# A change to a kernel

A Trainium2 kernel in raw Bass. Each change is traced through the code before it is run; then its result is given, and at the end why.

## The inputs

From the reference program:

~~~python
kernel_name = 'mk_dlrm_tower_d1_rec_r8_1f0086'
~~~

The reference program's inputs, by name, type and shape:

~~~text
r_bottom_output: float32 [2048, 128]
ids: int32 [2048, 26]
tbl_0: float32 [1000, 128]
tbl_1: float32 [1250, 128]
tbl_2: float32 [1250, 128]
tbl_3: float32 [1250, 128]
tbl_4: float32 [1250, 128]
tbl_5: float32 [1250, 128]
tbl_6: float32 [12500, 128]
tbl_7: float32 [1250, 128]
tbl_8: float32 [12500, 128]
tbl_9: float32 [12500, 128]
tbl_10: float32 [125000, 128]
tbl_11: float32 [12500, 128]
tbl_12: float32 [1250, 128]
tbl_13: float32 [1250, 128]
tbl_14: float32 [1250, 128]
tbl_15: float32 [12500, 128]
tbl_16: float32 [1250, 128]
tbl_17: float32 [12500, 128]
tbl_18: float32 [12500, 128]
tbl_19: float32 [1250, 128]
tbl_20: float32 [1000, 128]
tbl_21: float32 [1000, 128]
tbl_22: float32 [12500, 128]
tbl_23: float32 [1250, 128]
tbl_24: float32 [1250, 128]
tbl_25: float32 [1000, 128]
W_top1: float32 [479, 512]
b_top1: float32 [512]
W_top2: float32 [512, 256]
b_top2: float32 [256]
W_top3: float32 [256, 1]
~~~

## The kernel

This version passes the check below. Lines that stand in the diff are not repeated here, as marked.

~~~python
import concourse.bass as bass
from concourse import mybir
from contextlib import ExitStack
BATCH = 2048
D = 128
N_TABLES = 26
N_FEAT = N_TABLES + 1
P = 128
TILES = BATCH // P
PAIR = 2
STEPS = TILES // PAIR
MB = PAIR * P
ROWS_PER_BLOCK = 125
ONE_HOT = {1: 1250, 2: 1250, 3: 1250, 4: 1250, 5: 1250, 0: 1000, 20: 1000, 21: 1000, 25: 1000}
OH = list(ONE_HOT)
# ... lines 16 to 29 stand in the diff
ROWS_PER_K = 9
KT = N_FEAT // ROWS_PER_K
KP = ROWS_PER_K * HALF
# ... lines 33 to 73 stand in the diff
    ALU = mybir.AluOpType
    ctx = ExitStack()
    with ctx:
        def sb(name, shape, dt=fp32):
            return ctx.enter_context(nc.sbuf_tensor(name, shape, dt))
        def ps(name, shape):
            return ctx.enter_context(nc.psum_tensor(name, shape, fp32))
        def sem(name):
            return ctx.enter_context(nc.semaphore(name))
        NG = len(GATHERED)
        ids_sb = sb("ids_sb", [P, TILES, NG], mybir.dt.uint32)
# ... lines 85 to 105 stand in the diff
        table_lo = sb("table_lo", [ROWS_PER_BLOCK, sum(OH_BLOCKS), D], fp32r)
        onehot = [sb(f"onehot{i}", [ROWS_PER_BLOCK, MAX_BLOCKS, MB], fp32r) for i in range(2)]
        ring = [ps(f"ring{i}", [P, GROUP, P]) for i in range(BANKS)]
        row_ids_ps = ps("row_ids_ps", [P, len(BLOCK_KINDS), 512 // len(BLOCK_KINDS)])
# ... lines 110 to 120 stand in the diff
        s_ident = sem("ident_ready")
        s_gz = sem("gram_psum_zeroed")
        s_emb = [[sem(f"gathered_{s}_{j}") for j in range(GROUPS)] for s in range(PAIR)]
        s_hi = sem("table_hi_ready")
        s_lo = sem("table_lo_ready")
        s_oh = sem("onehot_ready")
        s_fill = sem("ring_filled")
        s_free = sem("ring_copied_out")
        s_gram = sem("gram_done")
        s_gT = sem("gram_transposed")
        s_wrap = sem("gram_wrapped")
        s_pack = sem("pairs_packed")
        s_m1 = sem("h1_products")
        s_h1 = sem("h1_ready")
        s_m2 = sem("h2_products")
        s_h2 = sem("h2_biased")
        s_y = sem("y_ready")
# ... lines 138 to 194 stand in the diff
        @block.gpsimd
        def _(pool):
            pool.memset(ident[:, :], 0.0).then_inc(s_id0, 1)
# ... lines 198 to 234 stand in the diff
                    for part in (table_hi, table_lo):
                        last = pe.matmul(out, part[:, OH_AT[m] + b, :], onehot[m % 2][:, b, :],
                                         start=(b == 0 and part is table_hi), stop=(b == n - 1 and part is table_lo))
                last.then_inc(s_fill, 1)
            def transpose_group(step, slot, j):
                entry = ("T", slot, j)
                rows = group_features(j)
                pe.wait_ge(s_emb[slot][j], 16 * len(rows) * (step + 1))
                wait_bank(step, entry)
                for i, (row, _) in enumerate(rows):
# ... lines 245 to 253 stand in the diff
                    pe.wait_ge(s_gT, step * PAIR + slot)
# ... lines 255 to 352 stand in the diff
        def _(act):
            def copy_out(step, entry):
                act.wait_ge(s_fill, filled(step, entry))
                bank = ring[bank_of(entry)]
                if entry[0] == "A":
# ... lines 358 to 503 stand in the diff
    from concourse import mybir as mb
    from concourse.bass_utils import run_bass_kernel_spmd as run
    nc = bacc.Bacc("TRN2", target_bir_lowering=False, num_devices=1)
    arrays = {}
    def dram_in(name, a):
        a = np.ascontiguousarray(a)
        arrays[name] = a
        return nc.dram_tensor(name, a.shape, mb.dt.from_np(a.dtype), kind="ExternalInput").ap()
    n_pairs = N_FEAT * HALF
    pair_row = {pair: i for i, pair in enumerate(zip(*(v.tolist() for v in np.triu_indices(N_FEAT, k=1))))}
    feature = [f + 1 for f in SLOTS]
    order = np.array([pair_row[tuple(sorted((feature[g], feature[(g + 1 + c) % N_FEAT])))]
                      for g in range(N_FEAT) for c in range(HALF)])
    row_ids = np.zeros((ROWS_PER_BLOCK, len(BLOCK_KINDS), MAX_BLOCKS), np.float32)
    for i, n in enumerate(BLOCK_KINDS):
        row_ids[:, i, :n] = np.arange(ROWS_PER_BLOCK * n).reshape(ROWS_PER_BLOCK, n)
    w1 = np.asarray(inputs["W_top1"])
    ids = np.asarray(inputs["ids"])
    by_row = GATHERED + OH[len(OH) - LAST_GATHERED:]
    tables = {f: dram_in(f"tbl_{f}", inputs[f"tbl_{f}"]) for f in range(N_TABLES)}
    args = [
        dram_in("bottom", np.asarray(inputs["r_bottom_output"]).T),
        dram_in("ids", ids[:, by_row].view(np.uint32).reshape(TILES, P, len(by_row)).transpose(1, 0, 2)),
        dram_in("oh_ids", ids[:, OH].reshape(STEPS, MB, len(OH)).transpose(0, 2, 1)),
        [tables[f] for f in by_row],
        [tables[f] for f in OH],
        dram_in("row_ids", row_ids),
        dram_in("w1_pairs", w1[order]),
        dram_in("w1_bottom", w1[n_pairs:]),
        dram_in("b1", np.asarray(inputs["b_top1"]).reshape(NT1, P).T),
        dram_in("w2", inputs["W_top2"]),
        dram_in("b2", np.asarray(inputs["b_top2"]).reshape(1, H2)),
        dram_in("w3", np.asarray(inputs["W_top3"]).reshape(1, H2)),
    ]
    y = nc.dram_tensor("y", (BATCH, 1), mb.dt.float32, kind="ExternalOutput").ap()
    dlrm_tower(nc, *args, y)
    r = run(nc, [arrays], core_ids=[0])
    return r.results[0]["y"]
~~~

## The check

Each version is built for the chip and then run in the instruction-level simulator with its race detector on. The run must end, and the outputs must be finite and agree with the reference within bounds. A version can fail by a data race, a semaphore race, a deadlock, NaN or inf, wrong values, a read of memory that it has not written, or a refusal by the build. The simulator fills memory that was never written with NaN and refuses most reads of bytes that still belong to an earlier tile.

## Change 1, to the kernel above

~~~diff
--- before.py
+++ after.py
@@ -16,14 +16,14 @@
 OH_BLOCKS = [ONE_HOT[f] // ROWS_PER_BLOCK for f in OH]
 MAX_BLOCKS = max(OH_BLOCKS)
 OH_AT = [sum(OH_BLOCKS[:m]) for m in range(len(OH))]
-STAGES = 2
 BLOCK_KINDS = sorted(set(OH_BLOCKS))
+STAGES = 3
 GATHERED = [f for f in range(N_TABLES) if f not in ONE_HOT]
+LAST_GATHERED = 0
 SLOTS = [-1] + GATHERED + OH
 N_ROWS = 1 + len(GATHERED)
 GROUP = 4
 GROUPS = -(-len(GATHERED) // GROUP)
-LAST_GATHERED = 0
 FPAD = 28
 QUAD = 32
 HALF = N_FEAT // 2
@@ -33,41 +33,36 @@
 TROW = N_FEAT + HALF
 H1, H2 = 512, 256
 NT1 = H1 // P
-AHEAD = [("A", m) for m in range(4)]
-READ_AFTER = {j: [4 + j] for j in range(GROUPS)}
-RING_T0 = [e for j in range(GROUPS) for e in [("T", 0, j)] + [("A", m) for m in READ_AFTER.get(j, [])]]
-BEFORE_GRAM, BEFORE_MLP_END = 2, GROUPS - 1
-RING = RING_T0 + [("T", 1, j) for j in range(GROUPS)] + AHEAD[:1] + [("P", 0)] + AHEAD[1:2] + [("P", 1)] + AHEAD[2:]
+NOH = len(OH)
+WIDE = 112
+RING = [("A", 0), ("P", 1), ("A", 1), ("A", 2), ("A", 3)]
+RING += [e for j in range(GROUPS) for e in (("T", 0, j), ("A", 4 + j))]
+RING += [("T", 1, 0), ("T", 1, 1), ("T", 1, 2), ("P", 0), ("T", 1, 3), ("T", 1, 4)]
 ENTRIES = len(RING)
-NOT_IN_LAST = AHEAD
-LAST_RING = [e for e in RING if e not in NOT_IN_LAST]
-LAST_RING[-3:] = [("P", 0), ("T", 1, GROUPS - 1), ("P", 1)]
 BANKS = 3
-BANK = [i % BANKS for i in range(ENTRIES)]
-assert ENTRIES % BANKS != 1
+assert ENTRIES % BANKS == 0 and GROUPS == 5 and NOH == 9
 def group_features(j):
     return [(f - 1, f) for f in range(1 + j * GROUP, min(1 + (j + 1) * GROUP, N_ROWS))]
-def is_last(step):
-    return isinstance(step, int) and step == STEPS - 1
 def bank_of(entry):
-    return BANK[RING.index(entry)]
+    return RING.index(entry) % BANKS
 def filled(step, entry):
-    if isinstance(step, int) and step == 0 and entry in AHEAD:
-        return AHEAD.index(entry) + 1
-    body = step - 1 if entry in AHEAD else step
-    ring = LAST_RING if is_last(body) else RING
-    return len(AHEAD) + ENTRIES * body + ring.index(entry) + 1
-def freed(body, entry):
-    ring = LAST_RING if is_last(body) else RING
-    i = ring.index(entry)
-    ahead_of_it = [k for k in range(i) if bank_of(ring[k]) == bank_of(entry)]
-    if ahead_of_it:
-        before = ahead_of_it[-1]
-    elif isinstance(body, int) and body == 0:
-        return max([n + 1 for n, e in enumerate(AHEAD) if bank_of(e) == bank_of(entry)], default=0)
-    else:
-        before = max(k for k in range(ENTRIES) if BANK[k] == bank_of(entry)) - ENTRIES
-    return len(AHEAD) + ENTRIES * body + before + 1
+    if entry == ("P", 1):
+        return ENTRIES * (step + 1) + (0 if isinstance(step, int) and step == STEPS - 1 else 1)
+    i = RING.index(entry)
+    if isinstance(step, int) and step == 0 and i == 0:
+        return 1
+    return ENTRIES * step + i
+def freed(step, entry):
+    if entry == ("P", 1):
+        return ENTRIES * (step + 1) + 1 - BANKS
+    at = filled(step, entry)
+    if isinstance(step, int) and step == 0 and entry != ("P", 1):
+        i = RING.index(entry)
+        before = [k for k in range(i % BANKS, i, BANKS) if RING[k] != ("P", 1)]
+        return filled(0, RING[before[-1]]) if before else 0
+    return at - BANKS
+def columns(tiles):
+    return slice(tiles[0] * P, (tiles[-1] + 1) * P)
 def dlrm_tower(nc, bottom, ids, oh_ids, tables, oh_tables, row_ids, w1_pairs, w1_bottom, b1, w2, b2, w3, y):
     fp32, fp32r = mybir.dt.float32, mybir.dt.float32r
     ACT = mybir.ActivationFunctionType
@@ -85,21 +80,21 @@
         botT = sb("botT", [D, PAIR, P])
         emb = sb("emb", [P, PAIR, NG, D])
         embT = sb("embT", [D, PAIR, P, FPAD])
-        gramT = sb("gramT", [P, PAIR, N_FEAT + 1, TROW])
-        pairs = sb("pairs", [P, PAIR, KT * KP])
-        pairsT = sb("pairsT", [KP, KT, PAIR, P])
+        gramT = sb("gramT", [P, N_FEAT + 1, TROW])
+        pairs = sb("pairs", [P, KT * KP])
+        pairsT = sb("pairsT", [KP, KT, P])
         w1z_sb = sb("w1z_sb", [KP, KT, H1])
         w1b_sb = sb("w1b_sb", [D, H1])
         w2_sb = sb("w2_sb", [P, NT1, H2])
         w3_sb = sb("w3_sb", [P, H2])
         b1_sb = sb("b1_sb", [P, NT1])
         b2_sb = sb("b2_sb", [P, H2])
-        h1_sb = sb("h1_sb", [P, NT1, MB])
+        h1_sb = sb("h1_sb", [P, NT1, P])
         h2_sb = sb("h2_sb", [P, PAIR, H2])
         y_cols = sb("y_cols", [P, TILES])
         y_rows = sb("y_rows", [TILES, P])
         ident = sb("ident", [P, P])
-        oh_ids_sb = sb("oh_ids_sb", [ROWS_PER_BLOCK, len(OH), MB], mybir.dt.int32)
+        oh_ids_sb = sb("oh_ids_sb", [P, NOH, MB], mybir.dt.int32)
         row_ids_sb = sb("row_ids_sb", [ROWS_PER_BLOCK, len(BLOCK_KINDS), MAX_BLOCKS])
         staged = [sb(f"staged{i}", [ROWS_PER_BLOCK, MAX_BLOCKS, D]) for i in range(STAGES)]
         table_hi = sb("table_hi", [ROWS_PER_BLOCK, sum(OH_BLOCKS), D], fp32r)
@@ -110,11 +105,11 @@
         gram_ps = ps("gram_ps", [P, QUAD, QUAD])
         mlp_ps = [ps(f"mlp_ps{i}", [P, 512]) for i in range(2)]
         s_ids = sem("ids_loaded")
-        s_bot = sem("bottom_loaded")
+        s_bot = [sem(f"bottom_loaded_{s}") for s in range(PAIR)]
         s_bot_in = sem("bottom_in_embT")
         s_const = sem("row_ids_loaded")
         s_const_ps = sem("row_ids_in_psum")
-        s_oh_ids = [sem(f"one_hot_ids_loaded_{m}") for m in range(len(OH))]
+        s_oh_ids = [sem(f"one_hot_ids_loaded_{m}") for m in range(NOH)]
         s_tab = [sem(f"table_staged_{i}") for i in range(STAGES)]
         s_w = sem("weights_loaded")
         s_id0 = sem("ident_zeroed")
@@ -138,57 +133,59 @@
         s_yT = sem("y_transposed")
         s_rows = sem("y_rows_ready")
         s_out = sem("y_stored")
-        def mlp_bank(n, tiles):
-            if tiles == [1]:
-                return gram_ps[:, n * QUAD // 2:(n + 1) * QUAD // 2, :].rearrange("p q g -> p (q g)")
-            return mlp_ps[n][:, :]
-        def columns(tiles):
-            return slice(tiles[0] * P, (tiles[-1] + 1) * P)
-        def of_tile_0(step):
-            return [e for e in RING_T0 if not (is_last(step) and e in NOT_IN_LAST)]
-        def nth(step, m):
-            return len(OH) * step + m + 1
+        def made(step, m):
+            if step == 0 or m > 1:
+                return NOH * step + m + 1
+            return NOH * step + 2 - m
         block = ctx.enter_context(nc.Block())
         @block.sync
         def _(sp):
-            def load_bottom(step):
-                sp.dma_start(botT[:, :, :].rearrange("d s b -> d (s b)"), bottom[:, bass.ds(step * MB, MB)]).then_inc(s_bot, 16)
+            def load_bottom(step, slot):
+                t = step * PAIR + slot
+                sp.dma_start(botT[:, slot, :], bottom[:, t * P:(t + 1) * P]).then_inc(s_bot[slot], 16)
             def load_oh_ids(step, m):
-                sp.dma_start(oh_ids_sb[:, m, :], oh_ids[bass.ds(step, 1), m, :].to_broadcast([ROWS_PER_BLOCK, MB])).then_inc(s_oh_ids[m], 16)
+                sp.dma_start(oh_ids_sb[:, m, :], oh_ids[step:step + 1, m, :].to_broadcast([P, MB])).then_inc(s_oh_ids[m], 16)
             def reload_oh_ids(step, m):
-                sp.wait_ge(s_oh, nth(step - 1, m))
-                load_oh_ids(step, m)
+                if step < STEPS:
+                    sp.wait_ge(s_oh, made(step - 1, m))
+                    load_oh_ids(step, m)
+            def load_table(m):
+                n = OH_BLOCKS[m]
+                rows = oh_tables[m].rearrange("(p n) d -> p n d", n=n)
+                for part in (slice(0, WIDE), slice(WIDE, ROWS_PER_BLOCK)):
+                    sp.dma_start(staged[m % STAGES][part, 0:n, :], rows[part]).then_inc(s_tab[m % STAGES], 16)
             sp.dma_start(ids_sb[:, :, :], ids).then_inc(s_ids, 16)
             sp.dma_start(row_ids_sb[:, :, :], row_ids).then_inc(s_const, 16)
-            for m, n in enumerate(OH_BLOCKS):
+            for m in range(NOH):
                 load_oh_ids(0, m)
                 if m >= STAGES:
                     sp.wait_ge(s_hi, m - STAGES + 1)
                     sp.wait_ge(s_lo, m - STAGES + 1)
-                sp.dma_start(staged[m % STAGES][:, 0:n, :], oh_tables[m].rearrange("(p n) d -> p n d", n=n)).then_inc(s_tab[m % STAGES], 16)
-                if m == 0:
-                    load_bottom(0)
+                load_table(m)
+                if m == 2:
+                    for slot in range(PAIR):
+                        load_bottom(0, slot)
             sp.dma_start(w1z_sb[:, :, :], w1_pairs.rearrange("(k p) n -> p k n", p=KP)).then_inc(s_w, 16)
             sp.dma_start(w1b_sb[:, :], w1_bottom).then_inc(s_w, 16)
             sp.dma_start(w2_sb[:, :, :], w2.rearrange("(k p) n -> p k n", p=P)).then_inc(s_w, 16)
             sp.dma_start(w3_sb[:, :], w3.to_broadcast([P, H2])).then_inc(s_w, 16)
             sp.dma_start(b1_sb[:, :], b1).then_inc(s_w, 16)
             sp.dma_start(b2_sb[:, :], b2.to_broadcast([P, H2])).then_inc(s_w, 16)
-            def loads_of(step):
-                for m in range(len(AHEAD) + 1, len(OH)):
-                    reload_oh_ids(step, m)
-            def reload_bottom(step):
-                sp.wait_ge(s_m1, step * NT1)
-                load_bottom(step)
-            for m in range(len(AHEAD) + 1):
+            for m in (1, 0):
                 reload_oh_ids(1, m)
-            with sp.Fori(1, STEPS - 1) as step:
-                loads_of(step)
-                reload_bottom(step)
-                for m in range(len(AHEAD) + 1):
+            for step in range(STEPS):
+                if step > 0:
+                    sp.wait_ge(s_bot_in, (step - 1) * PAIR + 2)
+                    sp.wait_ge(s_m1, NT1 * ((step - 1) * PAIR + 2))
+                    load_bottom(step, 1)
+                for m in range(2, NOH):
                     reload_oh_ids(step + 1, m)
-            loads_of(STEPS - 1)
-            reload_bottom(STEPS - 1)
+                for m in (1, 0):
+                    reload_oh_ids(step + 2, m)
+                if step + 1 < STEPS:
+                    sp.wait_ge(s_bot_in, step * PAIR + 1)
+                    sp.wait_ge(s_m1, NT1 * (step * PAIR + 1))
+                    load_bottom(step + 1, 0)
             sp.wait_ge(s_rows, 1)
             sp.dma_start(y.rearrange("(t p) o -> t (p o)", p=P), y_rows[:, :]).then_inc(s_out, 16)
             sp.wait_ge(s_out, 16)
@@ -198,37 +195,30 @@
             pool.wait_ge(s_id0, 1)
             pool.affine_select(out=ident[:, :], in_=ident[:, :], compare_op=ALU.not_equal, fill=1.0,
                                base=0, pattern=[[-1, P]], channel_multiplier=1).then_inc(s_ident, 1)
-            def gather(step, slot):
-                for j in range(GROUPS):
-                    if step > 0:
-                        pool.wait_ge(s_fill, filled(step - 1, ("T", slot, j)))
-                    for row, _ in group_features(j):
-                        pool.indirect_dma_start(
-                            out=emb[:, slot, row, :], out_offset=None, in_=tables[row],
-                            in_offset=bass.IndirectOffsetOnAxis(ap=ids_sb[:, step * PAIR + slot, row:row + 1], axis=0),
-                        ).then_inc(s_emb[slot][j], 16)
             pool.wait_ge(s_ids, 16)
             for step in range(STEPS):
                 for slot in range(PAIR):
-                    gather(step, slot)
+                    for j in range(GROUPS):
+                        if step > 0:
+                            pool.wait_ge(s_fill, filled(step - 1, ("T", slot, j)))
+                        for row, _ in group_features(j):
+                            pool.indirect_dma_start(
+                                out=emb[:, slot, row, :], out_offset=None, in_=tables[row],
+                                in_offset=bass.IndirectOffsetOnAxis(ap=ids_sb[:, step * PAIR + slot, row:row + 1], axis=0),
+                            ).then_inc(s_emb[slot][j], 16)
         @block.tensor
         def _(pe):
-            def wait_bank(body, entry):
-                n = freed(body, entry)
+            def wait_bank(step, entry):
+                n = freed(step, entry)
                 if not (isinstance(n, int) and n == 0):
                     pe.wait_ge(s_free, n)
-            def read_table(step, body, m, first=False):
+            def read_table(step, m, first):
                 entry = ("A", m)
-                pe.wait_ge(s_oh, nth(step, m))
+                pe.wait_ge(s_oh, m + 1 if first else NOH * step + max(m + 1, 2))
                 if first:
+                    pe.wait_ge(s_hi, m + 1)
                     pe.wait_ge(s_lo, m + 1)
-                    pe.wait_ge(s_hi, m + 1)
-                if body is not None:
-                    wait_bank(body, entry)
-                else:
-                    before = [k for k in range(m) if bank_of(("A", k)) == bank_of(entry)]
-                    if before:
-                        pe.wait_ge(s_free, before[-1] + 1)
+                wait_bank(step, entry)
                 out = ring[bank_of(entry)][:, 0:PAIR, :].rearrange("p s b -> p (s b)")
                 n = OH_BLOCKS[m]
                 for b in range(n):
@@ -245,9 +235,8 @@
                     last = pe.transpose(ring[bank_of(entry)][:, i, :], emb[:, slot, row, :], ident[:, :])
                 last.then_inc(s_fill, 1)
             def gram(step, slot, first):
-                pe.wait_ge(s_free, filled(step, of_tile_0(step)[-1] if slot == 0 else ("T", 1, GROUPS - 1)))
-                if slot == 0:
-                    pe.wait_ge(s_bot_in, step + 1)
+                pe.wait_ge(s_free, filled(step, ("A", NOH - 1) if slot == 0 else ("T", 1, GROUPS - 1)))
+                pe.wait_ge(s_bot_in, step * PAIR + slot + 1)
                 if first and slot == 0:
                     pe.wait_ge(s_gz, 1)
                 else:
@@ -255,98 +244,80 @@
                 for q in range(QUAD):
                     for s in range(P // QUAD):
                         e = embT[:, slot, s * QUAD + q, 0:N_FEAT]
-                        last = pe.matmul(gram_ps[s * QUAD:s * QUAD + N_FEAT, q, 0:N_FEAT], e, e,
-                                         start=True, stop=True)
+                        last = pe.matmul(gram_ps[s * QUAD:s * QUAD + N_FEAT, q, 0:N_FEAT], e, e, start=True, stop=True)
                 last.then_inc(s_gram, 1)
             def transpose_pairs(step, slot):
                 entry = ("P", slot)
                 pe.wait_ge(s_pack, step * PAIR + slot + 1)
                 wait_bank(step, entry)
                 for k in range(KT):
-                    last = pe.transpose(ring[bank_of(entry)][0:KP, k, :], pairs[:, slot, k * KP:(k + 1) * KP], ident[:, :])
+                    last = pe.transpose(ring[bank_of(entry)][0:KP, k, :], pairs[:, k * KP:(k + 1) * KP], ident[:, :])
                 last.then_inc(s_fill, 1)
-            def h1_products(p, n, tiles, pairs_in=None, h2_before=None):
-                at = slice(tiles[0], tiles[-1] + 1)
-                for m in [0, 1] if n == 0 else [n] if n > 1 else []:
-                    if m >= 2:
-                        pe.wait_ge(s_h1, p * NT1 + m - 1)
-                    elif h2_before is not None:
-                        pe.wait_ge(s_h2, h2_before - 1 + m)
-                    pe.matmul(mlp_bank(m % 2, tiles)[:, 0:P * len(tiles)], w1b_sb[:, m * P:(m + 1) * P],
-                              botT[:, at, :].rearrange("d s b -> d (s b)"), start=True, stop=False)
-                if n == 0:
-                    pe.wait_ge(s_free, pairs_in)
+            def h1_bottom(step, slot, n):
+                pe.matmul(mlp_ps[n % 2][:, 0:P], w1b_sb[:, n * P:(n + 1) * P], botT[:, slot, :], start=True, stop=False)
+            def h1_pairs(n):
                 for k in range(KT):
-                    last = pe.matmul(mlp_bank(n % 2, tiles)[:, 0:P * len(tiles)], w1z_sb[:, k, n * P:(n + 1) * P],
-                                     pairsT[:, k, at, :].rearrange("p s b -> p (s b)"), start=False, stop=(k == KT - 1))
+                    last = pe.matmul(mlp_ps[n % 2][:, 0:P], w1z_sb[:, k, n * P:(n + 1) * P], pairsT[:, k, :],
+                                     start=False, stop=(k == KT - 1))
                 last.then_inc(s_m1, 1)
-            def h2_products(p, tile, tiles):
-                bank = mlp_bank(tile - tiles[0], tiles)
+            def h1_begin(step, slot, before):
+                if before:
+                    pe.wait_ge(s_h2, step * PAIR + slot)
+                h1_bottom(step, slot, 0)
+                h1_bottom(step, slot, 1)
+                pe.wait_ge(s_free, filled(step, ("P", slot)))
+                h1_pairs(0)
+                h1_pairs(1)
+            def h1_end(step, slot):
+                for n in range(2, NT1):
+                    pe.wait_ge(s_h1, NT1 * (step * PAIR + slot) + n - 1)
+                    h1_bottom(step, slot, n)
+                    h1_pairs(n)
+            def h2_products(step, slot):
+                t = step * PAIR + slot
                 for k in range(NT1):
-                    if tile == tiles[0] and k == 0:
-                        pe.wait_ge(s_h1, (p + 1) * NT1 - 1)
-                    if tile == tiles[0] and k == NT1 - 1:
-                        pe.wait_ge(s_h1, (p + 1) * NT1)
-                    last = pe.matmul(bank[:, 0:H2], h1_sb[:, k, columns([tile])], w2_sb[:, k, :],
-                                     start=(k == 0), stop=(k == NT1 - 1))
+                    if k == 0:
+                        pe.wait_ge(s_h1, NT1 * t + NT1 - 1)
+                    if k == NT1 - 1:
+                        pe.wait_ge(s_h1, NT1 * t + NT1)
+                    last = pe.matmul(mlp_ps[0][:, 0:H2], h1_sb[:, k, :], w2_sb[:, k, :], start=(k == 0), stop=(k == NT1 - 1))
                 last.then_inc(s_m2, 1)
-            both = [0, 1]
-            def first_tile(step, first):
-                entries = of_tile_0(step)
-                for entry in entries:
-                    if entry == entries[-1] and not first:
-                        h2_products(step - 1, 0, both)
-                    if entry[0] == "T":
-                        transpose_group(step, 0, entry[2])
-                    else:
-                        read_table(step, step, entry[1], first)
-                for j in range(BEFORE_GRAM):
-                    transpose_group(step, 1, j)
+            def step_of(step, first):
+                read_table(step, 0, first)
+                if not first:
+                    transpose_pairs(step - 1, 1)
+                read_table(step, 1, first)
+                if not first:
+                    h1_begin(step - 1, 1, True)
+                    h1_end(step - 1, 1)
+                read_table(step, 2, first)
+                read_table(step, 3, first)
+                for j in range(GROUPS):
+                    transpose_group(step, 0, j)
+                    read_table(step, 4 + j, first)
+                transpose_group(step, 1, 0)
+                transpose_group(step, 1, 1)
                 gram(step, 0, first)
-                for j in range(BEFORE_GRAM, BEFORE_MLP_END):
-                    transpose_group(step, 1, j)
-            def step_of(step, first):
-                first_tile(step, first)
-                if not first:
-                    h2_products(step - 1, 1, both)
-                for j in range(BEFORE_MLP_END, GROUPS):
-                    transpose_group(step, 1, j)
-                read_table(step + 1, step, 0)
-                gram(step, 1, first)
-                transpose_pairs(step, 0)
-                read_table(step + 1, step, 1)
-                transpose_pairs(step, 1)
+                transpose_group(step, 1, 2)
                 if first:
                     pe.wait_ge(s_w, 16 * 6)
-                h1_products(step, 0, both, filled(step, ("P", 1)), None if first else step * PAIR)
-                h1_products(step, 1, both)
-                read_table(step + 1, step, 2)
-                h1_products(step, 2, both)
-                h1_products(step, 3, both)
-                read_table(step + 1, step, 3)
-            def last_step(step):
-                first_tile(step, False)
-                h2_products(step - 1, 1, both)
+                else:
+                    h2_products(step - 1, 1)
                 transpose_pairs(step, 0)
-                h1_products(step, 0, [0], filled(step, ("P", 0)), step * PAIR)
-                h1_products(step, 1, [0])
-                for j in range(BEFORE_MLP_END, GROUPS):
-                    transpose_group(step, 1, j)
-                h1_products(step, 2, [0])
-                gram(step, 1, False)
-                h1_products(step, 3, [0])
-                h2_products(step, 0, [0])
-                transpose_pairs(step, 1)
-                for n in range(NT1):
-                    h1_products(step + 1, n, [1], filled(step, ("P", 1)))
-                h2_products(step + 1, 1, [1])
+                transpose_group(step, 1, 3)
+                h1_begin(step, 0, not first)
+                transpose_group(step, 1, 4)
+                h1_end(step, 0)
+                gram(step, 1, first)
+                h2_products(step, 0)
             pe.wait_ge(s_ident, 1)
-            for m in range(len(AHEAD)):
-                read_table(0, None, m, True)
             step_of(0, True)
-            with pe.Fori(1, STEPS - 1) as step:
+            with pe.Fori(1, STEPS) as step:
                 step_of(step, False)
-            last_step(STEPS - 1)
+            transpose_pairs(STEPS - 1, 1)
+            h1_begin(STEPS - 1, 1, True)
+            h1_end(STEPS - 1, 1)
+            h2_products(STEPS - 1, 1)
             pe.wait_ge(s_y, TILES)
             pe.transpose(mlp_ps[1][0:TILES, 0:P], y_cols[:, :], ident[:, :]).then_inc(s_yT, 1)
         @block.scalar
@@ -358,146 +329,130 @@
                     out, src = embT[:, :, :, N_ROWS + entry[1]], bank[:, 0:PAIR, :]
                 elif entry[0] == "T":
                     rows = group_features(entry[2])
-                    n = len(rows)
-                    at = rows[0][1]
+                    at, n = rows[0][1], len(rows)
                     out, src = embT[:, entry[1], :, at:at + n], bank[:, 0:n, :].rearrange("p f b -> p b f")
                 else:
-                    out, src = pairsT[:, :, entry[1], :], bank[0:KP, 0:KT, :]
+                    out, src = pairsT[:, :, :], bank[0:KP, 0:KT, :]
                 nc.scalar.copy(out, src).then_inc(s_free, 1)
             def pack_pairs(step, slot):
                 t = step * PAIR + slot
                 act.wait_ge(s_gT, t + 1)
-                nc.scalar.copy(gramT[:, slot, HALF + 1:N_FEAT, N_FEAT:TROW],
-                               gramT[:, slot, HALF + 1:N_FEAT, 0:HALF]).then_inc(s_wrap, 1)
+                nc.scalar.copy(gramT[:, HALF + 1:N_FEAT, N_FEAT:TROW], gramT[:, HALF + 1:N_FEAT, 0:HALF]).then_inc(s_wrap, 1)
                 act.wait_ge(s_wrap, t + 1)
-                skew = gramT[:, slot, :, :].rearrange("p g f -> p (g f)")[:, 1:1 + N_FEAT * (TROW + 1)]
-                nc.scalar.copy(pairs[:, slot, :].rearrange("p (g c) -> p g c", c=HALF),
+                skew = gramT[:, :, :].rearrange("p g f -> p (g f)")[:, 1:1 + N_FEAT * (TROW + 1)]
+                nc.scalar.copy(pairs[:, :].rearrange("p (g c) -> p g c", c=HALF),
                                skew.rearrange("p (g c) -> p g c", c=TROW + 1)[:, :, 0:HALF]).then_inc(s_pack, 1)
-            def h1_relu(p, n, tiles):
-                act.wait_ge(s_m1, p * NT1 + n + 1)
-                nc.scalar.activation(h1_sb[:, n, columns(tiles)], mlp_bank(n % 2, tiles)[:, 0:P * len(tiles)], ACT.Relu,
-                                     bias=b1_sb[:, n:n + 1]).then_inc(s_h1, 1)
-            both = [0, 1]
-            def bottom_in(step):
-                act.wait_ge(s_bot, 16 * (step + 1))
-                nc.scalar.copy(embT[:, :, :, 0], botT[:, :, :]).then_inc(s_bot_in, 1)
-            def first_tile(step, first):
-                bottom_in(step)
-                for entry in of_tile_0(step):
-                    copy_out(step, entry)
-                for j in range(BEFORE_MLP_END):
-                    copy_out(step, ("T", 1, j))
-            def step_of(step, first):
-                first_tile(step, first)
-                for j in range(BEFORE_MLP_END, GROUPS):
-                    copy_out(step, ("T", 1, j))
-                pack_pairs(step, 0)
-                pack_pairs(step, 1)
-                copy_out(step + 1, ("A", 0))
-                copy_out(step, ("P", 0))
-                copy_out(step + 1, ("A", 1))
-                copy_out(step, ("P", 1))
-                if first:
-                    act.wait_ge(s_w, 16 * 6)
-                h1_relu(step, 0, both)
-                h1_relu(step, 1, both)
-                copy_out(step + 1, ("A", 2))
-                h1_relu(step, 2, both)
-                h1_relu(step, 3, both)
-                copy_out(step + 1, ("A", 3))
-            def last_step(step):
-                first_tile(step, False)
+            def h1_relu(step, slot, n):
+                act.wait_ge(s_m1, NT1 * (step * PAIR + slot) + n + 1)
+                nc.scalar.activation(h1_sb[:, n, :], mlp_ps[n % 2][:, 0:P], ACT.Relu, bias=b1_sb[:, n:n + 1]).then_inc(s_h1, 1)
+            def bottom_in(step, slot):
+                act.wait_ge(s_bot[slot], 16 * (step + 1))
+                nc.scalar.copy(embT[:, slot, :, 0], botT[:, slot, :]).then_inc(s_bot_in, 1)
+            def round_table(m):
+                n = OH_BLOCKS[m]
+                act.wait_ge(s_tab[m % STAGES], 32 * (m // STAGES + 1))
+                nc.scalar.copy(table_hi[:, OH_AT[m]:OH_AT[m] + n, :], staged[m % STAGES][:, 0:n, :]).then_inc(s_hi, 1)
+            def table_out(step, m):
+                copy_out(step, ("A", m))
+                if step == 0 and m + STAGES < NOH:
+                    round_table(m + STAGES)
+            def step_of(step):
+                if step > 0:
+                    act.wait_ge(s_gram, step * PAIR)
+                    pack_pairs(step - 1, 1)
+                table_out(step, 0)
+                if step > 0:
+                    copy_out(step - 1, ("P", 1))
+                table_out(step, 1)
+                if step > 0:
+                    for n in range(NT1):
+                        h1_relu(step - 1, 1, n)
+                bottom_in(step, 0)
+                table_out(step, 2)
+                table_out(step, 3)
+                for j in range(GROUPS):
+                    copy_out(step, ("T", 0, j))
+                    table_out(step, 4 + j)
+                bottom_in(step, 1)
+                copy_out(step, ("T", 1, 0))
+                copy_out(step, ("T", 1, 1))
+                copy_out(step, ("T", 1, 2))
                 pack_pairs(step, 0)
                 copy_out(step, ("P", 0))
-                h1_relu(step, 0, [0])
-                h1_relu(step, 1, [0])
-                for j in range(BEFORE_MLP_END, GROUPS):
-                    copy_out(step, ("T", 1, j))
-                h1_relu(step, 2, [0])
-                h1_relu(step, 3, [0])
-                pack_pairs(step, 1)
-                copy_out(step, ("P", 1))
-                for n in range(NT1):
-                    h1_relu(step + 1, n, [1])
-            for m, n in enumerate(OH_BLOCKS):
-                act.wait_ge(s_tab[m % STAGES], 16 * (m // STAGES + 1))
-                nc.scalar.copy(table_hi[:, OH_AT[m]:OH_AT[m] + n, :], staged[m % STAGES][:, 0:n, :]).then_inc(s_hi, 1)
-                if m + 1 >= STAGES and m + 1 - STAGES < len(AHEAD):
-                    copy_out(0, ("A", m + 1 - STAGES))
-            step_of(0, True)
-            with act.Fori(1, STEPS - 1) as step:
-                step_of(step, False)
-            last_step(STEPS - 1)
+                copy_out(step, ("T", 1, 3))
+                if step == 0:
+                    act.wait_ge(s_w, 16 * 6)
+                h1_relu(step, 0, 0)
+                h1_relu(step, 0, 1)
+                copy_out(step, ("T", 1, 4))
+                h1_relu(step, 0, 2)
+                h1_relu(step, 0, 3)
+            for m in range(STAGES):
+                round_table(m)
+            for step in range(STEPS):
+                step_of(step)
+            pack_pairs(STEPS - 1, 1)
+            copy_out(STEPS - 1, ("P", 1))
+            for n in range(NT1):
+                h1_relu(STEPS - 1, 1, n)
             act.wait_ge(s_yT, 1)
             nc.scalar.copy(y_rows[:, :], mlp_ps[1][0:TILES, 0:P]).then_inc(s_rows, 1)
         @block.vector
         def _(dve):
-            def make_onehot(step, m, first=False):
+            def make_onehot(step, m):
                 n = OH_BLOCKS[m]
                 dve.wait_ge(s_oh_ids[m], 16 * (step + 1))
-                if not (first and m < 2):
-                    before = (step, m - 2) if m >= 2 else (step - 1, max(k for k in range(len(OH)) if k % 2 == m % 2))
-                    dve.wait_ge(s_fill, filled(before[0], ("A", before[1])))
+                if m >= 2:
+                    dve.wait_ge(s_fill, filled(step, ("A", m - 2)))
+                elif step > 0:
+                    dve.wait_ge(s_fill, filled(step - 1, ("A", max(k for k in range(NOH) if k % 2 == m % 2))))
                 rows = row_ids_ps[0:ROWS_PER_BLOCK, BLOCK_KINDS.index(n), 0:n]
                 nc.vector.tensor_tensor(
                     out=onehot[m % 2][:, 0:n, :],
-                    in0=oh_ids_sb[:, m, :].unsqueeze(1).to_broadcast([ROWS_PER_BLOCK, n, MB]),
+                    in0=oh_ids_sb[0:ROWS_PER_BLOCK, m, :].unsqueeze(1).to_broadcast([ROWS_PER_BLOCK, n, MB]),
                     in1=rows.unsqueeze(2).to_broadcast([ROWS_PER_BLOCK, n, MB]),
                     op=ALU.is_equal).then_inc(s_oh, 1)
+            def split_lo(m):
+                n = OH_BLOCKS[m]
+                dve.wait_ge(s_tab[m % STAGES], 32 * (m // STAGES + 1))
+                dve.wait_ge(s_hi, m + 1)
+                nc.vector.tensor_tensor(out=table_lo[:, OH_AT[m]:OH_AT[m] + n, :], in0=staged[m % STAGES][:, 0:n, :],
+                                        in1=table_hi[:, OH_AT[m]:OH_AT[m] + n, :].bitcast(fp32), op=ALU.subtract).then_inc(s_lo, 1)
             def transpose_gram(step, slot):
                 t = step * PAIR + slot
                 dve.wait_ge(s_gram, t + 1)
-                nc.vector.transpose(gramT[:, slot, 0:N_FEAT, 0:QUAD],
-                                    gram_ps[:, :, 0:N_FEAT].rearrange("p q g -> p g q")).then_inc(s_gT, 1)
-            def y_of(step, slot, tiles):
+                if t > 0:
+                    dve.wait_ge(s_pack, t)
+                nc.vector.transpose(gramT[:, 0:N_FEAT, 0:QUAD], gram_ps[:, :, 0:N_FEAT].rearrange("p q g -> p g q")).then_inc(s_gT, 1)
+            def y_of(step, slot):
                 t = step * PAIR + slot
                 dve.wait_ge(s_m2, t + 1)
-                nc.vector.tensor_tensor(out=h2_sb[:, slot, :], in0=mlp_bank(slot - tiles[0], tiles)[:, 0:H2],
-                                        in1=b2_sb[:, :], op=ALU.add).then_inc(s_h2, 1)
+                nc.vector.tensor_tensor(out=h2_sb[:, slot, :], in0=mlp_ps[0][:, 0:H2], in1=b2_sb[:, :], op=ALU.add).then_inc(s_h2, 1)
                 dve.wait_ge(s_h2, t + 1)
                 nc.vector.scalar_tensor_tensor(out=h2_sb[:, slot, :], in0=h2_sb[:, slot, :], scalar=0.0, in1=w3_sb[:, :],
-                                               op0=ALU.max, op1=ALU.mult, accum_out=y_cols[:, bass.ds(t, 1)]).then_inc(s_y, 1)
-            both = [0, 1]
-            def step_of(step, first):
-                if not first:
-                    for m in range(len(AHEAD) + 1, len(OH)):
-                        make_onehot(step, m)
-                    y_of(step - 1, 0, both)
-                make_onehot(step + 1, 0)
-                transpose_gram(step, 0)
-                make_onehot(step + 1, 1)
-                if not first:
-                    y_of(step - 1, 1, both)
-                transpose_gram(step, 1)
-                for m in range(2, len(AHEAD) + 1):
-                    make_onehot(step + 1, m)
-            def last_step(step):
-                for m in range(len(AHEAD) + 1, len(OH)):
-                    make_onehot(step, m)
-                y_of(step - 1, 0, both)
-                transpose_gram(step, 0)
-                y_of(step - 1, 1, both)
-                transpose_gram(step, 1)
-                y_of(step, 0, [0])
-                y_of(step, 1, [1])
-            def split_lo(m):
-                n = OH_BLOCKS[m]
-                dve.wait_ge(s_tab[m % STAGES], 16 * (m // STAGES + 1))
-                dve.wait_ge(s_hi, m + 1)
-                nc.vector.tensor_tensor(out=table_lo[:, OH_AT[m]:OH_AT[m] + n, :], in0=staged[m % STAGES][:, 0:n, :],
-                                        in1=table_hi[:, OH_AT[m]:OH_AT[m] + n, :].bitcast(fp32), op=ALU.subtract).then_inc(s_lo, 1)
+                                               op0=ALU.max, op1=ALU.mult, accum_out=y_cols[:, t:t + 1]).then_inc(s_y, 1)
             nc.vector.memset(gram_ps[:, :, :], 0.0).then_inc(s_gz, 1)
             dve.wait_ge(s_const, 16)
             nc.vector.tensor_copy(row_ids_ps[0:ROWS_PER_BLOCK, :, 0:MAX_BLOCKS], row_ids_sb[:, :, :]).then_inc(s_const_ps, 1)
             dve.wait_ge(s_const_ps, 1)
-            for m in range(len(OH)):
-                make_onehot(0, m, True)
+            for m in range(NOH):
+                make_onehot(0, m)
                 split_lo(m)
-            step_of(0, True)
             dve.wait_ge(s_w, 16 * 6)
-            with dve.Fori(1, STEPS - 1) as step:
-                step_of(step, False)
-            last_step(STEPS - 1)
+            for step in range(STEPS):
+                if step > 0:
+                    for m in range(2, NOH):
+                        make_onehot(step, m)
+                if step + 1 < STEPS:
+                    make_onehot(step + 1, 1)
+                transpose_gram(step, 0)
+                if step + 1 < STEPS:
+                    make_onehot(step + 1, 0)
+                if step > 0:
+                    y_of(step - 1, 1)
+                transpose_gram(step, 1)
+                y_of(step, 0)
+            y_of(STEPS - 1, 1)
 def kernel(**inputs):
     import numpy as np
     import concourse.bacc as bacc
~~~

### Trace

1. The diff in order.
- Constants: `STAGES` 3; `RING` rebuilt with 21 entries as A0, P1, A1, A2, A3, T00, A4, T01, A5, T02, A6, T03, A7, T04, A8, T10, T11, T12, P0, T13, T14; `filled` and `freed` rewritten.
- Buffers: `gramT`, `pairs`, `pairsT`, `h1_sb` become single; `oh_ids_sb` gets 128 partitions; `s_bot` is per slot.
- sync: per-slot bottom loads, two DMAs per table on one `s_tab`, loops unrolled.
- gpsimd: the gather is inlined.
- PE: `step_of` reordered, MLP per tile, P1 and its MLP moved into the next step.
- ACT: new order, table rounding interleaved with step 0.
- DVE: one-hots 1 and 0 of the next step made early, in that order.

2. Does the count in `filled` match PE's order? Step 0 skips P1, so A0 is 1, A1 (index 2) is 2, and T14 is 20. Step 1: A0 is 21, P1 of step 0 is `ENTRIES * (step + 1) + 1` = 22, A1 is 23. PE in `step_of` issues A0, P1 of step-1, A1, A2, A3, the T0/A pairs, T10, T11, T12, P0, T13, T14, which is the ring order. ACT's `copy_out` calls run in the same order. At the end T14 of step 7 is 167 and P1 of step 7 takes the `STEPS - 1` branch, 168. The symbolic loop asks for P1 only up to step 6, 148, as ACT does. The counts agree.

3. Bank reuse through `freed`. Step 0: A0, A1 and A3 give 0 (the entry before A3 in bank 1 is the skipped P1); A2 waits for 1 (A0), T00 for 2 (A1), A4 for 3 (A2), T01 for 4 (A3). Step 1: A0 waits for 18, which is P0 at index 18, bank 0. P1 of step 0 waits for 19 (T13, bank 1). A1 waits for 20 (T14, bank 2). The last P1 waits for 21*8+1-3 = 166, T13 of step 7. Each names the previous user of the bank, so PE never writes a ring bank that ACT is reading.

4. One-hots. DVE makes 0..8 (`s_oh` 1..9), then step 1's m=1 (10) and m=0 (11), then m=2..8 (12..18). `made(1, 1)` = 9+2-1 = 10, `made(1, 0)` = 11, `made(1, 2)` = 12. PE waits for `NOH * step + max(m + 1, 2)`, so A0 and A1 both wait for 11. Reuse: m=1 waits for A7, m=0 for A8, the last readers of `onehot[1]` and `onehot[0]`; m>=2 waits for A(m-2). Reloads of `oh_ids_sb` wait for `made(step - 1, m)`, after the compare has read the row. This closes.

5. Table staging. Each table adds 32 to `s_tab[m % 3]` from parts of 112 and 13 rows, and readers wait for `32 * (m // STAGES + 1)`. Could a later table's increments fill the count? Table 3 is loaded only after `s_hi` and `s_lo` reach 1, by which time both waits on table 0 have passed. The full total is awaited, as the Trainium skill's DMA page requires for several DMAs on one semaphore. Does the interleaving deadlock? ACT rounds 0..2, then 3 after A0, up to 8 after A5. A3 needs `s_hi` 4, given after A0; A8 needs 9, given after A5. `make_onehot(0, 2)` waits for A0, which needs only `split_lo(0)`, already issued. No cycle.

6. embT. A-entries write both slots, so step s+1's A0 must follow both grams of step s. `act.wait_ge(s_gram, step * PAIR)` stands before every later write. `gram(step, 0)` waits for A8 in `s_free`, which covers all T0 and A entries, and for `s_bot_in` 2*step+1; slot 1 waits for T14 and 2*step+2. ACT runs `bottom_in` in that order. Complete.

7. gramT is single now. `transpose_gram` waits for `s_pack` >= t, so the previous pack has finished reading. Does the skew read unwritten bytes? The last start is 1+26*41 = 1067, 13 elements to 1079, the end of row 26. Rows 14..26 have columns 27..39 written by the wrap; row 13 ends at column 26. Nothing unwritten is read.

8. `pairs` and `pairsT` are single. Before packing (step-1, 1) ACT has copied P0 out, so its `s_fill` wait proves that PE read `pairs`; before (step, 0) it has copied P1 of step-1. Before writing `pairsT` ACT has run all four `h1_relu` of the previous tile, whose `s_m1` waits prove the products finished. Safe.

9. h1_sb and the MLP banks. `h1_begin` waits for `s_h2` >= t: DVE has read `mlp_ps[0]`, so h2 of tile t-1 is done with `h1_sb`. Bank 1: h2 itself waited for `s_h1` 4*t+4 of its own tile, so relu 3 has read bank 1. n=2 waits for relu 0 and n=3 for relu 1. h2 into bank 0 waits for relu 2 (`NT1 * t + NT1 - 1`). The two open groups sit in separate banks, so neither start clears the other's bits. No PSUM collision here. Tile 0 skips the wait, with no earlier user.

10. botT. `load_bottom(step + 1, 0)` waits for `s_bot_in` 2*step+1 and `s_m1` 4*(2*step+1); slot 1 waits likewise for its own copy and all four products. PE sees the data through the `s_bot_in` wait of its gram, always before that tile's `h1_begin`.

11. Could the four queues lock? Trip s=1: DVE's step 0 has already made both first one-hots and `y_of(0, 0)`. PE does A0, then P1 needs ACT's pack, which needs DVE's `transpose_gram(0, 1)`, already behind DVE. ACT copies A0, P1, A1, then relus; PE does A1, then the MLP. sync's `load_bottom(1, 1)` waits for `s_m1` 8, reached there, before ACT needs `bottom_in(1, 1)` after A8. `load_bottom(1, 0)` waited only for 4 and for `s_oh` 11. Later, `h1_begin(1, 0)` needs `y_of(0, 1)`, which DVE runs after `transpose_gram(1, 0)` and before `transpose_gram(1, 1)`; its h2 precedes on PE. T14 is transposed after `h1_begin`, and ACT takes it after relus 0 and 1. PE in `h1_end` needs only relus 0 and 1. No cycle.

12. Ends and space. Step 7 loads and makes nothing for step 8, by `step < STEPS` and `step + 1 < STEPS`. After the loop PE runs P1, h1 and h2 of tile 15; ACT and DVE mirror it; `s_y` reaches 16. The third staging tile adds 5120 bytes per partition, while `gramT` alone gives back 4480, and `h1_sb`, `pairs` and `pairsT` more. PSUM is still 3+1+2+2 = 8 banks. The new operands are narrower slices of the same tiles, and the 112:125 slice is a DMA only.

13. No fault was found. The riskiest new access is ACT's write of both embT slots for step s+1 while PE may still be in gram of slot 1; `act.wait_ge(s_gram, step * PAIR)` closes it. The arithmetic is unchanged apart from tile width, so the forecast is a pass.

Verdict before the run: it passes the check (chance of passing: 90 in 100).

### Result

The version passed the check. It also gave the right result on a Trainium2 chip.

## Why change 1 passed

A near version deadlocked:

~~~text
DeadlockException: Deadlock detected!
simulate(): machine quiescent with 53 timeline(s) still parked — deadlock:
  core 0 I-1219: parked on SemWait { wait: SyncWait { sync_type: semaphore, id: 136, ant_name: Some("ring_copied_out"), wait_mode: sem_ge_imm, wait_value: Some(1), wait_reg: None }, receive_overhead_ns: 29 }
  core 0 I-1236: parked on 
~~~

From that version to this one (the hunks that bear on the fault; 2 others are left out):

~~~diff
--- before.py
+++ after.py
@@ -347,21 +349,29 @@
                 act.wait_ge(s_bot[slot], 16 * (step + 1))
                 nc.scalar.copy(embT[:, slot, :, 0], botT[:, slot, :]).then_inc(s_bot_in, 1)
+            def round_table(m):
+                n = OH_BLOCKS[m]
+                act.wait_ge(s_tab[m % STAGES], 32 * (m // STAGES + 1))
+                nc.scalar.copy(table_hi[:, OH_AT[m]:OH_AT[m] + n, :], staged[m % STAGES][:, 0:n, :]).then_inc(s_hi, 1)
+            def table_out(step, m):
+                copy_out(step, ("A", m))
+                if step == 0 and m + STAGES < NOH:
+                    round_table(m + STAGES)
             def step_of(step):
                 if step > 0:
                     act.wait_ge(s_gram, step * PAIR)
                     pack_pairs(step - 1, 1)
-                copy_out(step, ("A", 0))
+                table_out(step, 0)
                 if step > 0:
                     copy_out(step - 1, ("P", 1))
-                copy_out(step, ("A", 1))
+                table_out(step, 1)
                 if step > 0:
                     for n in range(NT1):
                         h1_relu(step - 1, 1, n)
                 bottom_in(step, 0)
-                copy_out(step, ("A", 2))
-                copy_out(step, ("A", 3))
+                table_out(step, 2)
+                table_out(step, 3)
                 for j in range(GROUPS):
                     copy_out(step, ("T", 0, j))
-                    copy_out(step, ("A", 4 + j))
+                    table_out(step, 4 + j)
                 bottom_in(step, 1)
                 copy_out(step, ("T", 1, 0))
@@ -378,7 +388,6 @@
                 h1_relu(step, 0, 2)
                 h1_relu(step, 0, 3)
-            for m, n in enumerate(OH_BLOCKS):
-                act.wait_ge(s_tab[m % STAGES], 32 * (m // STAGES + 1))
-                nc.scalar.copy(table_hi[:, OH_AT[m]:OH_AT[m] + n, :], staged[m % STAGES][:, 0:n, :]).then_inc(s_hi, 1)
+            for m in range(STAGES):
+                round_table(m)
             for step in range(STEPS):
                 step_of(step)
~~~

The place that could most easily have broken is the start of step 0, where ACT both rounds tables and empties the ring. `table_out` keeps it right: ACT rounds tables 0 to 2, then copies A0 out before rounding table 3, and so on.

In the near version ACT ran all nine roundings before any `copy_out`. By the code, PE fills A0 and A1 and then parks on A2, whose `freed` value is 1. The printed message shows exactly this wait: "ring_copied_out", value 1. DVE's `make_onehot(0, 4)` waits for A2 to be filled, so `split_lo(4)` never runs and `s_lo` stays at 4. sync's load of table 7 needs `s_lo` 5 (`m - STAGES + 1`), so ACT waits for ever on table 7's `s_tab`, and never frees A0. The message prints only the PE wait in full, so the other members of the cycle come from the code.

The rule comes from the code: each engine's instructions run in order, so a copy must not stand behind work that needs it. In this version rounding 7 follows A4's copy, and `split_lo(4)` needs A2 filled, which A0's copy allows, and table 4 rounded, which follows A1's copy.

The trace in hindsight. The forecast was right. Step 5 decided it: it names the interleaving "after A0" and "after A5", the order whose absence locked the near version, but of DVE's waits it tests only `make_onehot(0, 2)`, and it does not follow table 7's load through `s_lo` 5.

Step 5 is brief in "which needs only `split_lo(0)`": A0 also waits for `s_oh` 1 and `s_hi` 1, but `split_lo(0)` runs after both, so the step holds. Step 11 is false in "waited only for 4 and for `s_oh` 11": `load_bottom(1, 0)` also waits for `s_bot_in` 1. Neither changes the order found.

The pass settles the doubts on embT, `freed` and the queues in the simulator; the right result on the chip is reported too. Step 13 ranks embT as riskiest, but the staging cycle was closer to breaking.

To carry over. When one engine both prepares staged data and empties a ring, follow the start-up trips through every load gate and bank wait, and check that no copy-out stands behind a preparation that depends on it.
